# A change to a kernel

A Trainium2 kernel in raw Bass. Each change is traced through the code before it is run; then its result is given, and at the end why.

## The inputs

From the reference program:

~~~python
kernel_name = 'mk_flamingo_gated_d1_seqx_r8_79acd5'
~~~

The reference program's inputs, by name, type and shape:

~~~text
x: float32 [2, 512, 128]
ctx_1024: float32 [2, 154, 128]
g_xattn: float32 [1]
g_ffn: float32 [1]
L0_xattn_Wq: float32 [128, 128]
L0_xattn_Wk: float32 [128, 128]
L0_xattn_Wv: float32 [128, 128]
L0_xattn_Wo: float32 [128, 128]
L0_ffn_Wr: float32 [128, 8]
L0_ffn_W1: float32 [8, 128, 512]
L0_ffn_b1: float32 [8, 512]
L0_ffn_W2: float32 [8, 512, 128]
L0_ffn_b2: float32 [8, 128]
~~~

## The kernel

This version passes the check below. Parts that the changes do not touch are left out, as marked.

~~~python
from contextlib import ExitStack
import concourse.bass as bass
from concourse import mybir
F32 = mybir.dt.float32
F32R = mybir.dt.float32r
BF16 = mybir.dt.bfloat16
F16 = mybir.dt.float16
U32 = mybir.dt.uint32
ALU = mybir.AluOpType
ACT = mybir.ActivationFunctionType
AX = mybir.AxisListType
P = 128
B, S, D = 2, 512, 128
C = 154
H, HD = 16, 8
T = B * S
NT = T // P
QT = S // P
# ... lines 19 to 21 left out
E, F = 8, 512
FC = F // P
TOPK = 2
CAP = max(1, int(T * 1.25 / E))
SLOTS = TOPK * CAP
ST = -(-SLOTS // P)
STORED = E - 2
PLACES = (E * SLOTS // P + 1) * P
LAST = SLOTS - (ST - 1) * P
ROW = 132
SCALE = float(HD) ** -0.5
# ... lines 33 to 38 stand in the diff
SPLIT_FIRST = 4
ON_CHIP = 2
PICKED = 3
PRODUCTS = ((0, 0), (0, 1), (1, 0))
# ... lines 43 to 46 left out
def build(nc, x, ctxT, gx, gf, wqT, wkT, wvT, woT, wr, w1, b1T, w2, b2T, out):
    with ExitStack() as stack:
# ... lines 49 to 52 left out
        def sem(name):
            return stack.enter_context(nc.semaphore(name))
        slots = nc.dram_tensor("slots", (PLACES, ROW), F32, kind="Internal").ap()
        results = nc.dram_tensor("results", (TOPK * T, D), F32, kind="Internal").ap()
        X = sb("X", [P, NT, D])
        CT = sb("CT", [P, B, P + 4 * 32])
        WKQ = sb("WKQ", [P, 2 * D])
        WK, WQ = WKQ[:, 0:D], WKQ[:, D:2 * D]
        WV, WO = (sb(n, [P, D]) for n in ("WV", "WO"))
# ... lines 62 to 67 left out
        zeros = sb("zeros", [P, D])
        slot0 = sb("slot0", [P, ROW])
        identf = sb("identf", [P, P])
        identb = sb("identb", [P, P], BF16)
# ... lines 72 to 79 left out
        upto = sb("upto", [P, P], BF16)
        ones = sb("ones", [P, P], BF16)
# ... lines 82 to 111 left out
        p0 = p0_all[:, :].rearrange("p (t j q) -> p t j q", t=2, j=4)
# ... lines 113 to 120 left out
        attn = sb("attn", [P, QT, 2, 4 * 2 * HD])
        attnT = CT[:, :, :].rearrange("p b k -> p (b k)")
        gate = sb("gate", [P, 2])
        x1 = X
# ... lines 125 to 129 left out
        WOR = sb("WOR", [P, E])
        gated = WKQ[:, 0:D + E]
        std = sb("std", [P, NT])
        given = sb("given", [P, NT, E])
        logits = sb("logits", [P, NT, E])
        best = sb("best", [P, NT, E])
        best_at = sb("best_at", [P, NT, E], U32)
        onehot = sb("onehot", [P, NT, TOPK, E], BF16)
# ... lines 138 to 194 left out
        av = psum("av", [P, 512])
        turn = [psum(f"turn{n}", [P, 512]) for n in range(2)]
        x_in = [sem(f"x_in{b}") for b in range(B)]
        ctx_in, ctx_rep, wk_in, wv_in, wq_in, wo_in, small_in = (
            sem(n) for n in ("ctx_in", "ctx_rep", "wk_in", "wv_in", "wq_in", "wo_in", "small_in"))
# ... lines 200 to 202 left out
        consts1, consts2, consts3 = sem("consts1"), sem("consts2"), sem("consts3")
        laid = sem("laid")
        vec_step = sem("vec_step")
        var_ready, rstd_ready, xn_ready = sem("var_ready"), sem("rstd_ready"), sem("xn_ready")
# ... lines 207 to 209 left out
        kT_split, kTr_first, kTr_ready, k_ready = sem("kT_split"), sem("kTr_first"), sem("kTr_ready"), sem("k_ready")
        xnT_ps, xnT_ready, q_ps, q_high, q_ready = (
            sem(n) for n in ("xnT_ps", "xnT_ready", "q_ps", "q_high", "q_ready"))
        turn_full, turn_free = sem("turn_full"), sem("turn_free")
        pack_ready = sem("pack_ready")
        sc_full, sc_free, pv_done = sem("sc_full"), sem("sc_free"), sem("pv_done")
        masked = sem("masked")
        oT_ready = sem("oT_ready")
        w_high, w_split, w_late_split = sem("w_high"), sem("w_split"), sem("w_late_split")
        upto_cleared = sem("upto_cleared")
        cleared, zeroed = sem("cleared"), sem("zeroed")
        gate_ready = sem("gate_ready")
        rows_ready = sem("rows_ready")
        onehot_ready, slot_ready = sem("onehot_ready"), sem("slot_ready")
        centre_ready, router_ready, gated_ready = sem("centre_ready"), sem("router_ready"), sem("gated_ready")
# ... lines 225 to 230 stand in the diff
        sel_ready, rows_high, rows_split = sem("sel_ready"), sem("rows_high"), sem("rows_split")
        xs_in = [sem(f"xs_in{e}") for e in range(E)]
        xsT_high = sem("xsT_high")
# ... lines 234 to 240 left out
        choice_in = [[sem(f"choice_in{k}{h}") for h in range(2)] for k in range(TOPK)]
        fin_ready, stored = sem("fin_ready"), sem("stored")
        x_d = x.rearrange("(n p) d -> p n d", p=P)
        out_d = out.rearrange("(n p) d -> p n d", p=P)
        res_d = results.rearrange("(g p n) d -> p g n d", g=TOPK, p=P)
# ... lines 246 to 254 stand in the diff
        maxima_first = maxima_todo[:shares[0]]
        FIRST_HEADS = 6
        def maxima_beside(g, n):
            todo = maxima_todo[sum(shares[:g + 1]):sum(shares[:g + 2])]
            cut = (0, 1, 2, 3, 4, 5, None) if g else (0, 1, 2, 4, 5, 6, None)
            return todo[cut[n]:cut[n + 1]]
        FOLD = (3, 5, 7)
        turns = shares[0] * ["maximum"] + [("pack", 0)]
        for g in range(NG + 1):
# ... lines 264 to 273 stand in the diff
            h, c = divmod(t - QT, 2)
            return sc[:, 1 + h, c * (D + E):c * (D + E) + D]
        def last_logits(t):
# ... lines 277 to 283 stand in the diff
            sp.dma_start(X[:, 0:QT, :], x_d[:, 0:QT, :]).then_inc(x_in[0], 16)
            sp.dma_start(CT[:, :, 0:C], ctxT[:, :, 0:C]).then_inc(ctx_in, 16)
            sp.dma_start(CT[:, :, C:CP], ctxT[:, :, 0:CP - C]).then_inc(ctx_in, 16)
            sp.dma_start(X[:, QT:NT, :], x_d[:, QT:NT, :]).then_inc(x_in[1], 16)
            sp.dma_start(WV[:, :], wvT).then_inc(wv_in, 16)
            sp.wait_ge(zero_ready, 1)
            sp.dma_start(slots.rearrange("(p n) r -> p n r", p=P),
                         slot0[:, :].unsqueeze(1).to_broadcast([P, PLACES // P, ROW])).then_inc(laid, 16)
            def clear_table(g):
                sp.dma_start(res_d[:, g], zeros[:, :].unsqueeze(1).to_broadcast([P, NT, D])).then_inc(laid, 16)
            for g in range(TOPK):
# ... lines 295 to 299 left out
            sp.dma_start(WO[:, :], woT).then_inc(wo_in, 16)
            sp.dma_start(B2[:, :], b2T).then_inc(wo_in, 16)
            for e in range(E):
                if 2 <= e < SPLIT_FIRST:
                    sp.wait_ge(w_split, e - 1)
                if e == SPLIT_FIRST:
                    sp.wait_ge(pv_done, NG - 1)
                if e == SPLIT_FIRST + 2:
                    sp.wait_ge(pv_done, NG)
                sp.dma_start(w1_whole(e), w1[e]).then_inc(w_in[e], 16)
                sp.dma_start(w2_whole(e), w2[e].rearrange("(c p) d -> p c d", p=P)).then_inc(w_in[e], 16)
            sp.wait_ge(sent, 16 * NT * TOPK)
# ... lines 312 to 326 left out
        def _(pool):
# ... lines 328 to 349 left out
            def packing(dst, part_of):
                for pair, part in enumerate(part_of):
                    m = dst[:, part, :, :, pair, :]
                    last = pool.affine_select(out=m, in_=m, compare_op=ALU.not_equal, fill=1.0, base=0,
# ... lines 354 to 403 left out
            pool.memset(upto[:, :], 1.0).then_inc(upto_cleared, 1)
# ... lines 405 to 421 left out
            pool.iota(rows[:, :, D], pattern=[[1, NT]], base=0, channel_multiplier=NT,
                      allow_small_or_imprecise_dtypes=True).then_inc(consts3, 1)
            def split_weights(n):
# ... lines 425 to 428 left out
                last = pool.tensor_tensor(part[:, 1], w, part[:, 0], ALU.subtract)
                if n % 2:
                    last.then_inc(w_split, 1)
            def later_keys(g):
                pool.wait_ge(sc_free, 3 * g + 2)
                m = p0[:, g % 2, :, 0:P]
                pool.affine_select(out=m, in_=m, compare_op=ALU.is_ge, fill=0.0, base=0,
                                   pattern=[[0, 4], [1, P]], channel_multiplier=-1).then_inc(masked, 1)
            def send(k, t, choices=range(TOPK)):
                pool.wait_ge(slot_ready, k + 1)
                pool.wait_ge(ediff_ready, k + 1)
                pool.wait_ge(rows_ready, 1 if k == 0 else 2 + t - QT)
                for c in (TOPK * t + n for n in choices):
                    nc.gpsimd.indirect_dma_start(
# ... lines 443 to 450 stand in the diff
                    split_weights(2 * g)
                    split_weights(2 * g + 1)
                if g == SPLIT_FIRST:
                    pool.wait_ge(pool_step, steps[0])
                    pool.iota(token_row, pattern=[[1, NT], [NT, P]], base=0, channel_multiplier=0,
# ... lines 456 to 466 stand in the diff
                pool.wait_ge(index_ready, 1 if e <= ON_CHIP else 2)
                pool.wait_ge(y_ready, e + 1)
                for n in range(ST):
                    m = P if n < ST - 1 else LAST
                    nc.gpsimd.indirect_dma_start(
                        out=results, out_offset=bass.IndirectOffsetOnAxis(ap=result_of[0:m, e, n:n + 1], axis=0),
                        in_=y[0:m, e % 2, n, :], in_offset=None,
                        bounds_check=TOPK * T - 1, oob_is_err=False).then_inc(back[e % 2], 16)
        @block.scalar
        def _(act):
# ... lines 477 to 484 left out
            act.activation(kT[:, :, :], sc1[:, 0:B * CP], ACT.Copy).then_inc(kT_ready, 1)
            def turned_rows(b):
                act.wait_ge(xnT_ps, b + 1)
                act.activation(xnT[:, b, :], sc[:, b, :], ACT.Copy).then_inc(xnT_ready, 1)
            def high_queries(b):
                act.wait_ge(q_ps, b + 1)
                act.activation(qT[:, 0, b, :], (sc[:, 2, :], sc1[:, :])[b], ACT.Copy).then_inc(q_high, 1)
# ... lines 492 to 498 left out
            def place_values():
                act.wait_ge(kv_ps, 2)
                act.wait_ge(zeroed, 1)
                act.activation(v0[:, :, :, 0:HD],
                               av[:, 0:B * D].rearrange("p (b h d) -> p b h d", b=B, h=H),
                               ACT.Copy).then_inc(v_ready, 1)
                for j in range(4):
                    q = slice(32 * j, 32 * j + C1)
                    last_keys = av[q, B * D:2 * B * D].rearrange("p (b j i d) -> p b j i d", b=B, j=4, i=4)
                    act.activation(v1[q, :, :, j, 0:HD], last_keys[:, :, j], ACT.Copy).then_inc(v_ready, 1)
# ... lines 509 to 511 left out
            def pack(g):
                act.wait_ge(q_packed_ps, g + 1)
                act.activation(q_pack[:, g % 4, g // 4, :], turn[turns.index(("pack", g)) % 2][:, :],
                               ACT.Copy).then_inc(q_packed, 1)
# ... lines 516 to 518 left out
            act.activation(gate[:, :], G[:, :], ACT.Tanh).then_inc(gate_ready, 1)
            def high_weights(e):
                act.wait_ge(w_in[e], 32)
                act.activation(w1_part[:, e, 0], w1_whole(e), ACT.Copy)
                act.activation(w2_part(e)[:, 0], w2_whole(e), ACT.Copy).then_inc(w_high, 1)
            def copy_values(pair):
                act.wait_ge(pv_done, 2 * pair + 2)
                if pair >= 2:
                    act.wait_ge(turn_full, fold_use(pair - 2))
                pieces = 1 if pair < NG // 2 - 1 else 2
                for n in range(pieces):
                    q = slice(S // pieces * n, S // pieces * (n + 1))
                    act.activation(oT[:, pair % 2, q], av[:, q], ACT.Copy).then_inc(oT_ready, 1)
            def exp_of_difference(k):
                tiles = slice(*blocks[k])
                act.wait_ge(diff_ready, k + 1)
                act.wait_ge(consts3, 2)
                act.activation(rows[:, tiles, D + 1], diff[:, tiles], ACT.Exp).then_inc(ediff_ready, 1)
            for g in range(NG):
# ... lines 538 to 540 left out
                for pair in range(2):
                    heads = slice(2 * pair, 2 * pair + 2)
                    act.wait_ge(sc_full, 3 * g + pair + 1)
                    act.activation(p0[:, t, heads, :], sc[:, heads, :], ACT.Exp,
# ... lines 545 to 556 stand in the diff
                act.activation(attnT[:, q], TURNED[h][:, q], ACT.Copy).then_inc(attnT_ready, 1)
            def normalised(tiles):
                act.wait_ge(shift_ready, 1)
                for t in range(*tiles):
                    act.activation(rows[:, t, 0:D], last_x1(t), ACT.Identity, bias=shift[:, t:t + 1],
                                   scale=rstd[:, t:t + 1]).then_inc(rows_ready, 1)
            def high_of_rows(t0, t1):
                tiles = slice(t0, t1)
                act.wait_ge(rows_ready, 1 + max(0, t1 - QT))
                act.activation(rows_part[:, 0, tiles, :], rows[:, tiles, 0:D], ACT.Copy).then_inc(rows_high, 1)
            def keep_residual(h):
                act.wait_ge(x1_ps, h + 1)
                act.activation(x1[:, slice(*HALVES[h]), :], sc[:, 1 + h, 0:2 * (D + E)].rearrange(
                    "p (t c) -> p t c", t=2)[:, :, 0:D], ACT.Copy).then_inc(x1_copied, 1)
# ... lines 571 to 580 left out
            def high_rows(e):
# ... lines 582 to 584 left out
                act.activation(xsT[:, e % 2, 0, :], gathered(e), ACT.Copy).then_inc(xsT_high, 1)
# ... lines 586 to 592 left out
            act.wait_ge(wo_in, 32)
# ... lines 594 to 626 left out
            for h in range(2):
                act.wait_ge(sum_ps, h + 1)
                act.activation(sumT[:, h, :], turn[h][:, :], ACT.Copy).then_inc(sum_copied, 1)
        @block.tensor
        def _(pe):
            uses, full = [0], [0]
            occupied = [None, None]
            def bank(reader=None):
                n = uses[0] % 2
                uses[0] += 1
                if occupied[n]:
                    pe.wait_ge(*occupied[n])
                if reader is None:
                    full[0] += 1
                    reader = (turn_free, full[0])
                occupied[n] = reader
                return turn[n]
            def fill(ps, n):
# ... lines 645 to 655 stand in the diff
                          zeros[:, :].unsqueeze(1).to_broadcast([P, n, P]), start=True, stop=True,
                          skip_group_check=True)
            pe.wait_ge(ctx_in, 32)
            pe.wait_ge(wk_in, 16)
# ... lines 660 to 689 left out
            use_of = {}
            def maxima(todo):
                for b, qt, h0, nh, keys in todo:
                    ps = bank()
                    use_of["maxima", 4 * b + h0 // 4] = full[0]
                    if h0 % 4 + nh > 4:
                        use_of["maxima", 4 * b + h0 // 4 + 1] = full[0]
                    o = ps[:, 0:nh * keys].rearrange("p (h k) -> p h k", h=nh)
                    mm = pe.matmul(o, qT[:, 0, b, qt * P:qt * P + P], kTr[:, b, h0:h0 + nh, 0:keys],
                                   start=True, stop=(qt >= 2), skip_group_check=True)
                    if qt == 0:
                        mm = pe.matmul(o, identb[:, :], mask_q[:, 0:nh, :], start=False, stop=True,
                                       skip_group_check=True)
                    if qt == 1:
                        mm = pe.matmul(o[:, :, P:C], identb[:, :], mask_q[:, 0:nh, 0:C1], start=False,
                                       stop=True, skip_group_check=True)
                    mm.then_inc(turn_full, 1)
# ... lines 707 to 716 left out
            def scores(g):
                b, i = divmod(g, 4)
                pe.wait_ge(q_packed, g + 1)
                if g:
                    pe.wait_ge(sc_free, 3 * g - 1)
                for j in range(4):
                    q = slice(32 * j, 32 * j + 32)
                    mm = pe.matmul(sc[:, j, :], k_pack[q, i, b, 0:P], q_pack[q, i, b, :], start=True, stop=True,
                                   skip_group_check=True)
                    if j % 2:
                        mm.then_inc(sc_full, 1)
            def last_scores(g):
                b, i = divmod(g, 4)
                if g:
                    pe.wait_ge(sc_free, 3 * g)
                pe.matmul(sc1[:, 0:Q1], k1[:, b, i].rearrange("p j k -> p (j k)"), q_pack[:, i, b, P:S],
                          start=True, stop=False, skip_group_check=True)
                pe.matmul(sc1[:, 0:32], identb[:, :], mask_k1[:, :], start=False, stop=True,
                          skip_group_check=True).then_inc(sc_full, 1)
            def values(g):
                b, i = divmod(g, 4)
                if g and g % 2 == 0:
                    pe.wait_ge(oT_ready, g // 2)
                pe.wait_ge(sc_free, 3 * g + 3)
                pe.wait_ge(masked, g + 1)
                for j in range(4):
                    at = VW * (4 * j + i) - HD * (i % 2)
                    pe.matmul(av[32 * j:32 * j + VW, :],
                              v0[:, b].rearrange("p h d -> p (h d)")[:, at:at + VW], p0[:, g % 2, j, :],
                              start=(g % 2 == 0), stop=False, skip_group_check=True)
            def last_values(g):
                b, i = divmod(g, 4)
                at = 4 * VW * i - HD * (i % 2)
                pe.matmul(av[:, P:S], v1[:, b].rearrange("p i j d -> p (i j d)")[:, at:at + 4 * VW], p1[:, g % 2, :],
                          start=False, stop=True, skip_group_check=True).then_inc(pv_done, 1)
            def fold_parts(pair):
                pe.wait_ge(oT_ready, pair + 1)
                ps = bank()
                for t in range(QT):
# ... lines 756 to 808 stand in the diff
                    pe.wait_ge(wo_in, 32)
                    pe.wait_ge(small_in, 64)
                    pe.wait_ge(centre_ready, 1)
                    pe.transpose(ps[:, 0:D], WO[:, :], identf[:, :])
                    mm = pe.matmul(ps[:, D:D + E], centre[:, :], WR[:, :], start=True, stop=True,
                                   skip_group_check=True)
                else:
                    pe.wait_ge(router_ready, 1)
                    for t in range(QT):
                        mm = pe.matmul(ps[:, t * E:t * E + E], xnT[:, part, t * P:t * P + P], WRC, start=(t == 0),
                                       stop=True, skip_group_check=True)
                    if part == 0:
                        mm = pe.matmul(ps[:, QT * E:QT * E + E], WOT, WRC, start=False, stop=True,
                                       skip_group_check=True)
                mm.then_inc(turn_full, 1)
            def pack(g):
# ... lines 825 to 827 left out
                pe.wait_ge(turn_free, use_of["maxima", g])
                pack_maxima(i, ps).then_inc(q_packed_ps, 1)
            def project_values():
# ... lines 831 to 833 left out
                for b in range(B):
                    pe.matmul(av[:, b * D:b * D + D], CT[:, b, 0:P], WV[:, :], start=(b == 0), stop=True,
                              skip_group_check=True)
# ... lines 837 to 859 left out
            pe.wait_ge(consts3, 1)
            for g in range(NG + 1):
# ... lines 862 to 865 left out
                maxima(maxima_beside(g, 0))
                if g < NG:
                    scores(g)
                maxima(maxima_beside(g, 1))
# ... lines 870 to 872 left out
                if g < NG:
                    last_scores(g)
                if g in FOLD:
                    fold_parts(FOLD.index(g))
# ... lines 877 to 890 stand in the diff
                    values(g - 1)
                maxima(maxima_beside(g, 4))
                if 1 <= g <= NG:
                    last_values(g - 1)
# ... lines 895 to 903 stand in the diff
                ps = gathered(e)
                pe.wait_ge(sel_ready, SELECTED[e, k])
                if k == 0:
                    pe.wait_ge(sc_free, 3 * NG)
                    pe.wait_ge(oT_ready, NG // 2 + 1)
                if e == ON_CHIP:
                    pe.wait_ge(turn_free, full[0])
                for part, ready in enumerate((rows_high, rows_split)):
                    for t in range(*blocks[k]):
# ... lines 913 to 926 left out
            def add_rows(h):
                tiles = slice(*HALVES[h])
                o = sc[:, 1 + h, 0:2 * (D + E)].rearrange("p (t c) -> p t c", t=2)
                pe.wait_ge(router_ready, 3)
                pe.matmul(o[:, :, 0:D], identf[:, :], X[:, tiles, :], start=True, stop=False, skip_group_check=True)
                pe.matmul(o[:, :, D:D + E], identf[:, :], given[:, tiles, :], start=False, stop=False,
                          skip_group_check=True)
            def fold_half(h):
                pe.wait_ge(oT_ready, NG // 2 + h)
# ... lines 936 to 944 left out
            def add_attention(h):
                pe.wait_ge(attnT_ready, h + 1)
                pe.wait_ge(gated_ready, 1)
                for c in range(2):
                    q = (2 * h + c) * P
                    mm = pe.matmul(sc[:, 1 + h, c * (D + E):(c + 1) * (D + E)], attnT[:, q:q + P], gated,
                                   start=False, stop=True, skip_group_check=True)
                mm.then_inc(x1_ps, 1)
            pe.wait_ge(sc_free, 3 * NG)
# ... lines 954 to 958 left out
            turn_attention(1)
            for h in range(2):
                add_attention(h)
# ... lines 962 to 968 stand in the diff
                pe.wait_ge(xs_in[e], 16)
                if e < ON_CHIP + 2:
                    pe.wait_ge(turn_free, full[0])
                else:
                    pe.wait_ge(xsT_ready, e - 1)
                for n in range(ST):
                    m = P if n < ST - 1 else LAST
                    mm = pe.transpose(ps[:, n * P:n * P + m], xs[0:m, e, n, 0:D], identf[0:m, 0:m])
# ... lines 977 to 1059 left out
        def _(dve):
            steps, uses, banks, norms = [0], [0], [0], [0]
# ... lines 1062 to 1065 left out
            def bank():
                uses[0] += 1
                dve.wait_ge(turn_full, uses[0])
                banks[0] += 1
                return turn[(banks[0] - 1) % 2]
            def pass_bank():
                banks[0] += 1
            def statistics(tiles, src):
                for t in range(*tiles):
                    last = dve.bn_stats(stats[:, t, :], src[:, t, :])
                step(last)
                for t in range(*tiles):
                    last = dve.bn_aggr(mean_var[:, t, :], stats[:, t, :])
                step(last)
                v = mean_var[:, slice(*tiles), 1]
                dve.tensor_scalar(v, v, EPS, None, ALU.add).then_inc(var_ready, 1)
            def layernorm(tiles, src, dst, ready):
                norms[0] += 1
                dve.wait_ge(rstd_ready, norms[0])
                for t in range(*tiles):
                    last = dve.tensor_scalar(dst[:, t, 0:D], src[:, t, :], mean_var[:, t, 0:1],
                                             rstd[:, t:t + 1], ALU.subtract, ALU.mult)
                last.then_inc(ready, 1)
            def maxima(todo):
                for b, qt, h0, nh, keys in todo:
                    ps = bank()
                    dve.tensor_reduce(top[:, qt, h0:h0 + nh, 3 * HD],
                                      ps[:, 0:nh * keys].rearrange("p (h k) -> p h k", h=nh),
                                      AX.X, ALU.max).then_inc(turn_free, 1)
            def normalise(pair):
                ps = bank()[:, :].rearrange("p (n d) -> p n d", d=VW)
                step(dve.reciprocal(inv[:, pair], ps[:, :, 2 * HD:2 * HD + 2]))
                dve.tensor_tensor(attn[:, :, pair % 2].rearrange("p t (j r d) -> p t j r d", j=4, r=2),
                                  ps[:, :, 0:2 * HD].rearrange("p (t j) (r d) -> p t j r d", t=QT, r=2),
# ... lines 1100 to 1110 stand in the diff
                    dve.tensor_copy(wo_wr[:, :], ps[:, 0:D + E]).then_inc(turn_free, 1)
                    dve.wait_ge(turn_free, uses[0])
                else:
                    tiles = slice(QT * part, QT * part + QT)
                    if part == 0:
                        dve.tensor_copy(WOR[:, :], ps[:, QT * E:QT * E + E])
                    dve.tensor_tensor(given[:, tiles, :], ps[:, 0:QT * E].rearrange("p (t e) -> p t e", e=E),
                                      std[:, tiles].unsqueeze(2).to_broadcast([P, QT, E]),
# ... lines 1119 to 1141 stand in the diff
                    last = dve.max(best[:, t, :], logits[:, t, :])
                return last
            def largest_at(k):
                for t in range(*blocks[k]):
                    last = dve.max_index(best_at[:, t, :], best[:, t, :], logits[:, t, :])
                return last
            def mark(k):
                t0, t1 = blocks[k]
                n = t1 - t0
                dve.wait_ge(consts3, 2)
                dve.tensor_tensor(onehot[:, t0:t1],
                                  expert_no[:, :].unsqueeze(1).unsqueeze(2).to_broadcast([P, n, TOPK, E]),
                                  best_at[:, t0:t1, 0:TOPK].unsqueeze(3).to_broadcast([P, n, TOPK, E]),
                                  ALU.is_equal).then_inc(onehot_ready, 1)
                dve.tensor_tensor(diff[:, t0:t1], best[:, t0:t1, 1], best[:, t0:t1, 0], ALU.subtract)
            def places_of_experts(k):
                t0, t1 = blocks[k]
                n = t1 - t0
                cols = slice(TOPK * t0, TOPK * t1)
                dve.wait_ge(onehot_ready, k + 1)
                step(dve.tensor_tensor(picked[:, cols, :].rearrange("p (t k) e -> p t (k e)", k=TOPK),
                                       onehot[:, t0:t1].rearrange("p t k e -> p t (k e)"),
                                       base[:, :, :].rearrange("p k e -> p (k e)").unsqueeze(1)
# ... lines 1165 to 1171 stand in the diff
                places_of_experts(k)
            def normalise_half(h):
                n = slice(8 * h, 8 * h + 8)
                ps = FOLDED[h].rearrange("p (n d) -> p n d", d=VW)[:, n]
                dve.wait_ge(fold_ps, h + 1)
                step(dve.reciprocal(inv[:, 3, n], ps[:, :, 2 * HD:2 * HD + 2]))
                dve.tensor_tensor(attn[:, 2 * h:2 * h + 2, 1].rearrange("p t (j r d) -> p t j r d", j=4, r=2),
                                  ps[:, :, 0:2 * HD].rearrange("p (t j) (r d) -> p t j r d", t=2, r=2),
                                  inv[:, 3, n].rearrange("p (t j) r -> p t j r", t=2).unsqueeze(4)
                                  .to_broadcast([P, 2, 4, 2, HD]),
                                  ALU.mult).then_inc(attn_ready, 1)
            def choose_last():
                tiles = range(*blocks[1])
                for h, pair in enumerate(HALVES):
# ... lines 1186 to 1188 left out
                    for t in range(*pair):
                        last = dve.max(best[:, t, :], last_logits(t))
                step(last)
                for t in tiles:
                    last = dve.bn_aggr(mean_var[:, t, :], stats[:, t, :])
                step(last)
                v = mean_var[:, slice(*blocks[1]), 1]
                dve.tensor_scalar(v, v, EPS, None, ALU.add).then_inc(var_ready, 1)
                for t in tiles:
                    last = dve.max_index(best_at[:, t, :], best[:, t, :], last_logits(t))
# ... lines 1199 to 1201 left out
            def select_rows(k, e, first=0, last_one=QT, done=True):
                dve.wait_ge(slot_ready, k + 1)
                t0 = blocks[k][0] + first
                t1 = blocks[k][0] + last_one
# ... lines 1206 to 1210 left out
                last = dve.tensor_tensor(part.rearrange("p t (c s) -> p t c s", c=TOPK),
# ... lines 1212 to 1222 left out
            def scale_difference(k):
                tiles = slice(*blocks[k])
                dve.tensor_tensor(diff[:, tiles], diff[:, tiles], rstd[:, tiles], ALU.mult).then_inc(diff_ready, 1)
            def place(k):
                t0, t1 = blocks[k]
                cols = slice(TOPK * t0, TOPK * t1)
                ps = bank()
                dve.tensor_tensor(picked[:, cols, :],
                                  ps[:, 0:(t1 - t0) * TOPK * E].rearrange("p (c e) -> p c e", e=E),
                                  onehot[:, t0:t1].rearrange("p t k e -> p (t k) e"),
                                  ALU.mult).then_inc(turn_free, 1)
                dve.wait_ge(turn_free, uses[0])
                step(dve.tensor_reduce(rank[:, cols], picked[:, cols, :], AX.X, ALU.add))
                dve.tensor_scalar(over[:, cols], rank[:, cols], float(CAP), FAR, ALU.is_gt, ALU.mult)
                step(dve.tensor_tensor(first[:, cols], first[:, cols], rank[:, cols], ALU.add))
                dve.tensor_tensor(slot_f[:, cols], first[:, cols], over[:, cols], ALU.add)
                dve.tensor_tensor(slot_of[:, cols], first[:, cols], over[:, cols],
                                  ALU.add).then_inc(slot_ready, 1)
# ... lines 1241 to 1248 left out
            dve.tensor_reduce(minus_one[:, :], minus_raw[:, :, :], AX.XY, ALU.add).then_inc(minus_ready, 1)
# ... lines 1250 to 1252 left out
            dve.tensor_tensor(kTr[:, 0, 0:FIRST_HEADS],
                              kT_part[:, 0, 0, 0:C].unsqueeze(1).to_broadcast([P, FIRST_HEADS, C]),
                              head_mask[:, :, :].rearrange("p i j -> p (i j)")[:, 0:FIRST_HEADS].unsqueeze(2)
                              .to_broadcast([P, FIRST_HEADS, C]), ALU.mult).then_inc(kTr_first, 1)
            layernorm((QT, NT), X, xn, xn_ready)
# ... lines 1258 to 1260 left out
                                  ALU.subtract).then_inc(q_ready, 1)
            low_queries(0)
            dve.wait_ge(zeroed, 2)
# ... lines 1264 to 1298 stand in the diff
                    dve.wait_ge(rstd_ready, 2)
                    dve.tensor_tensor(std[:, :], mean_var[:, :, 1], rstd[:, :], ALU.mult)
                    dve.tensor_scalar(centre[:, :], identf[:, :], -1.0 / D, None, ALU.add).then_inc(centre_ready, 1)
                    dve.wait_ge(centre_ready, 1)
                if g in ROUTER:
                    router(ROUTER[g])
                if g == SPLIT_FIRST:
                    dve.wait_ge(gate_ready, 1)
                    dve.tensor_scalar(gated[:, 0:D], WO[:, :], gate[:, 0:1], None, ALU.mult)
                    dve.tensor_scalar(gated[:, D:D + E], WOR[:, :], gate[:, 0:1], None,
                                      ALU.mult).then_inc(gated_ready, 1)
# ... lines 1310 to 1313 left out
            dve.wait_ge(rstd_ready, 4)
            last_tiles = slice(*blocks[1])
            dve.scalar_tensor_tensor(shift[:, last_tiles], mean_var[:, last_tiles, 0], -1.0, rstd[:, last_tiles],
                                     ALU.mult, ALU.mult).then_inc(shift_ready, 1)
# ... lines 1318 to 1322 left out
            def results_and_weights(batch):
# ... lines 1324 to 1327 left out
                dve.tensor_tensor(result_of[:, batch, :], xs[:, batch, :, D], table_row[:, batch, :],
                                  ALU.add).then_inc(index_ready, 1)
# ... lines 1330 to 1333 left out
                dve.scalar_tensor_tensor(slot_weight[:, batch, :], share[:, 1, batch, :], gate[:, 1:2],
                                         share[:, 2, batch, :], ALU.mult, ALU.mult).then_inc(weights_ready, 1)
# ... lines 1336 to 1462 left out
~~~

## The check

Each version is built for the chip and then run in the instruction-level simulator with its race detector on. The run must end, and the outputs must be finite and agree with the reference within bounds. A version can fail by a data race, a semaphore race, a deadlock, NaN or inf, wrong values, a read of memory that it has not written, or a refusal by the build. The simulator fills memory that was never written with NaN and refuses most reads of bytes that still belong to an earlier tile.

## Change 1, to the kernel above

~~~diff
--- before.py
+++ after.py
@@ -33,6 +33,7 @@
 NEG = -1e30
 EPS = 1e-5
 FAR = 8192.0
+FINITE = 3e38
 NG = 4 * B
 VW = 32
 ONES_AT = (2 * HD, HD + 1)
@@ -225,6 +226,7 @@
         fold_ps, attn_ready, attnT_ps, attnT_ready = (
             sem(n) for n in ("fold_ps", "attn_ready", "attnT_ps", "attnT_ready"))
         x1_ps, x1_copied = sem("x1_ps"), sem("x1_copied")
+        first_turned_ps, first_turned = sem("first_turned_ps"), sem("first_turned")
         diff_ready, ediff_ready = sem("diff_ready"), sem("ediff_ready")
         sent = sem("sent")
         shift_ready = sem("shift_ready")
@@ -246,9 +248,8 @@
         NPIECES = 4
         blocks = ((0, QT), (QT, NT))
         HALVES = ((QT, QT + 2), (QT + 2, NT))
-        BESIDE = [(5, 0, 0), (6, 0, 2)]
-        BEHIND = [(5, 0, 1), (6, 0, 3)]
-        ROUTER = {2: "weights", 3: 0, 5: 1}
+        FIRST_TURNED, FIRST_PLACED = 5, 6
+        ROUTER = {2: "weights", 3: 0, 4: 1}
         maxima_todo = [(b, qt, *h) for b in range(B) for i in range(4) for qt in range(QT)
                        for h in groups_of_heads(qt) if h[0] // 4 == i]
         shares = (7, 8, 6, 6, 6, 5, 5, 1)
@@ -264,10 +265,12 @@
             turns += ["maximum" for n in (0, 1) for _ in maxima_beside(g, n)]
             turns += [("fold", FOLD.index(g))] if g in FOLD else []
             turns += ["maximum" for _ in maxima_beside(g, 2)]
-            turns += ["after" for when, _, _ in BESIDE if when == g]
+            turns += [("turned", 0)] if g == FIRST_TURNED else []
             turns += [("pack", g + 1)] if g + 1 < NG else []
-            turns += ["maximum" for n in (3, 4, 5) for _ in maxima_beside(g, n)]
-            turns += ["after" for when, _, _ in BEHIND if when == g]
+            turns += ["maximum" for _ in maxima_beside(g, 3)]
+            turns += ["added", "added"] if g == FIRST_TURNED else []
+            turns += ["placed"] if g == FIRST_PLACED else []
+            turns += ["maximum" for n in (4, 5) for _ in maxima_beside(g, n)]
             turns += ["router"] if g in ROUTER else []
         FOLDED, TURNED = (sc[:, 3, :], sc1[:, :]), (sc[:, 0, :], av[:, :])
         def last_x1(t):
@@ -277,7 +280,7 @@
             h, c = divmod(t - QT, 2)
             return sc[:, 1 + h, c * (D + E) + D:(c + 1) * (D + E)]
         def fold_use(pair):
-            return sum(t[0] != "pack" for t in turns[:turns.index(("fold", pair)) + 1])
+            return sum(t[0] not in ("pack", "turned") for t in turns[:turns.index(("fold", pair)) + 1])
         block = stack.enter_context(nc.Block())
         @block.sync
         def _(sp):
@@ -443,8 +446,8 @@
                         out=slots, out_offset=bass.IndirectOffsetOnAxis(ap=slot_of[:, c:c + 1], axis=0),
                         in_=rows[:, t, :], in_offset=None,
                         bounds_check=E * SLOTS - 1, oob_is_err=False).then_inc(sent, 16)
-            for g in range(NG):
-                if g == NG - 1:
+            for g in range(NG - 1):
+                if g == FIRST_PLACED:
                     root(blocks[0], 3)
                 later_keys(g)
                 if g < SPLIT_FIRST:
@@ -456,11 +459,9 @@
                               allow_small_or_imprecise_dtypes=True).then_inc(token_ready, 1)
             pool.wait_ge(laid, 16 * (1 + TOPK))
             pool.wait_ge(consts3, 2)
-            for t in range(QT // 2):
+            for t in range(QT):
                 send(0, t)
             root(blocks[1], 4)
-            for t in range(QT // 2, QT):
-                send(0, t)
             for t in range(QT, NT):
                 send(1, t)
             for e in range(STORED):
@@ -545,12 +546,15 @@
                                    scale=SCALE).then_inc(sc_free, 1)
                 act.wait_ge(sc_full, 3 * g + 3)
                 act.activation(p1[:, t, :], sc1[:, 0:Q1], ACT.Exp, scale=SCALE).then_inc(sc_free, 1)
+                if g == FIRST_TURNED:
+                    act.wait_ge(first_turned_ps, 1)
+                    act.activation(attnT, turn[turns.index(("turned", 0)) % 2][:, :], ACT.Copy).then_inc(first_turned, 1)
+                if g == FIRST_PLACED:
+                    exp_of_difference(0)
                 if g + 1 < NG:
                     pack(g + 1)
                 if g >= 2 and g % 2 == 0:
                     copy_values(g // 2 - 1)
-                if g == NG - 1:
-                    exp_of_difference(0)
             def copy_attention(h):
                 q = slice(2 * P * h, 2 * P * (h + 1))
                 act.wait_ge(attnT_ps, h + 1)
@@ -645,11 +649,6 @@
                 for _ in range(n):
                     pe.matmul(ps, identb[:, :], mask_q[:, :, :].rearrange("p h k -> p (h k)"), start=True, stop=True,
                               skip_group_check=True)
-            def add_zeros(ps, n):
-                for _ in range(n):
-                    pe.matmul(ps.rearrange("p (n d) -> p n d", n=2), identb[:, :],
-                              zeros[:, :].bitcast(BF16).unsqueeze(1).to_broadcast([P, 2, 2 * P]), start=False,
-                              stop=False, skip_group_check=True)
             pe.wait_ge(zero_ready, 1)
             for n in (4, 4, 2):
                 pe.matmul(sc[:, 3, 0:n * P].rearrange("p (n d) -> p n d", n=n), zeros[:, :],
@@ -756,53 +755,44 @@
                     mm = pe.transpose(ps[:, t * P:t * P + P], oT[:, pair % 2, t * P:t * P + P], identf[:, :])
                 mm.then_inc(turn_full, 1)
                 use_of["fold", pair] = full[0]
-            def post(k, n):
+            def turn_first():
+                pe.wait_ge(turn_free, use_of["fold", 1])
+                ps = bank((first_turned, 1))
+                for t in range(QT):
+                    mm = pe.transpose(ps[:, t * P:t * P + P], attn[:, t].rearrange("p n d -> p (n d)"), identf[:, :])
+                mm.then_inc(first_turned_ps, 1)
+            def project_first(h):
+                pe.wait_ge(first_turned, 1)
+                pe.wait_ge(gated_ready, 1)
+                ps = bank()
+                for c in range(2):
+                    q = (2 * h + c) * P
+                    mm = pe.matmul(ps[:, c * (D + E):(c + 1) * (D + E)], attnT[:, q:q + P], gated, start=(c == 0),
+                                   stop=True, skip_group_check=True)
+                mm.then_inc(turn_full, 1)
+            def count(k):
                 tiles = range(*blocks[k])
                 here = range(len(tiles))
-                if n == 0:
-                    pe.wait_ge(turn_free, use_of["fold", tiles[0] // QT * 2 + 1])
-                    ps = bank()
-                    for c, t in zip(here, tiles):
-                        mm = pe.transpose(ps[:, c * P:c * P + P],
-                                          attn[:, t % QT].rearrange("p n d -> p (n d)"), identf[:, :])
-                if n == 1:
-                    pe.wait_ge(turn_free, use_of[0, k])
-                    pe.wait_ge(router_ready, 2 + k)
-                    ps = bank()
-                    for c, t in zip(here, tiles):
-                        q = t % QT * P
-                        mm = pe.matmul(ps[:, c * E:c * E + E], attnT[:, q:q + P], WOR[:, :],
-                                       start=(c == 0), stop=True, skip_group_check=True)
-                if n == 2:
-                    pe.wait_ge(turn_free, use_of[0, k])
-                    pe.wait_ge(wo_in, 32)
-                    ps = bank()
-                    for c, t in zip(here, tiles):
-                        q = t % QT * P
-                        mm = pe.matmul(ps[:, c * D:c * D + D], attnT[:, q:q + P], WO[:, :],
-                                       start=(c == 0), stop=True, skip_group_check=True)
-                if n == 3:
-                    pe.wait_ge(consts3, 2)
-                    ps = bank()
-                    w = TOPK * E
-                    behind = range(tiles[0])
-                    for u in behind:
-                        pe.matmul(ps[:, 0:len(tiles) * w].rearrange("p (t c) -> p t c", c=w), ones[:, :],
-                                  onehot[:, u].rearrange("p k e -> p (k e)").unsqueeze(1)
-                                  .to_broadcast([P, len(tiles), w]), start=(u == 0), stop=False,
-                                  skip_group_check=True)
-                    pe.wait_ge(onehot_ready, k + 1)
-                    mm = pe.matmul(ps[:, 0:len(tiles) * w], upto[:, :],
-                                   onehot[:, slice(*blocks[k])].rearrange("p t k e -> p (t k e)"),
-                                   start=not behind, stop=False, skip_group_check=True)
-                    for c, u in zip(here, tiles[:-1]):
-                        later = len(tiles) - 1 - c
-                        mm = pe.matmul(ps[:, (c + 1) * w:len(tiles) * w].rearrange("p (t c) -> p t c", c=w),
-                                       ones[:, :], onehot[:, u].rearrange("p k e -> p (k e)").unsqueeze(1)
-                                       .to_broadcast([P, later, w]), start=False, stop=True,
-                                       skip_group_check=True)
+                pe.wait_ge(consts3, 2)
+                ps = bank()
+                w = TOPK * E
+                behind = range(tiles[0])
+                for u in behind:
+                    pe.matmul(ps[:, 0:len(tiles) * w].rearrange("p (t c) -> p t c", c=w), ones[:, :],
+                              onehot[:, u].rearrange("p k e -> p (k e)").unsqueeze(1)
+                              .to_broadcast([P, len(tiles), w]), start=(u == 0), stop=False,
+                              skip_group_check=True)
+                pe.wait_ge(onehot_ready, k + 1)
+                mm = pe.matmul(ps[:, 0:len(tiles) * w], upto[:, :],
+                               onehot[:, slice(*blocks[k])].rearrange("p t k e -> p (t k e)"),
+                               start=not behind, stop=False, skip_group_check=True)
+                for c, u in zip(here, tiles[:-1]):
+                    later = len(tiles) - 1 - c
+                    mm = pe.matmul(ps[:, (c + 1) * w:len(tiles) * w].rearrange("p (t c) -> p t c", c=w),
+                                   ones[:, :], onehot[:, u].rearrange("p k e -> p (k e)").unsqueeze(1)
+                                   .to_broadcast([P, later, w]), start=False, stop=True,
+                                   skip_group_check=True)
                 mm.then_inc(turn_full, 1)
-                use_of[n, k] = full[0]
             def router(part):
                 ps = bank()
                 if part == "weights":
@@ -877,14 +867,16 @@
                 maxima(maxima_beside(g, 2))
                 if g == 5:
                     fill(av[:, :], 3)
-                if g == 6:
-                    add_zeros(av[:, :], 4)
-                for when, k, n in BESIDE:
-                    if when == g:
-                        post(k, n)
+                if g == FIRST_TURNED:
+                    turn_first()
                 if g + 1 < NG:
                     pack(g + 1)
                 maxima(maxima_beside(g, 3))
+                if g == FIRST_TURNED:
+                    for h in range(2):
+                        project_first(h)
+                if g == FIRST_PLACED:
+                    count(0)
                 if g == 1:
                     pe.wait_ge(v_ready, 5)
                 if 1 <= g <= NG:
@@ -895,9 +887,6 @@
                 maxima(maxima_beside(g, 5))
                 if g == 3:
                     pe.wait_ge(k_ready, 2)
-                for when, k, n in BEHIND:
-                    if when == g:
-                        post(k, n)
                 if g in ROUTER:
                     router(ROUTER[g])
             def gather_on_chip(e, k):
@@ -962,7 +951,7 @@
             gather_on_chip(0, 0)
             gather_on_chip(1, 0)
             fill(sc[:, 3, :], 4)
-            post(1, 3)
+            count(1)
             fill(sc[:, 0, :], 8)
             def gather(e):
                 ps = turn[e % 2]
@@ -1100,11 +1089,6 @@
                                   inv[:, pair].rearrange("p (t j) r -> p t j r", t=QT).unsqueeze(4)
                                   .to_broadcast([P, QT, 4, 2, HD]),
                                   ALU.mult).then_inc(turn_free, 1)
-            def copy_turned(dst, k):
-                t0, t1 = blocks[k]
-                ps = bank()
-                dve.tensor_copy(dst[:, t0 % QT * P:t0 % QT * P + (t1 - t0) * P],
-                                ps[:, 0:(t1 - t0) * P]).then_inc(turn_free, 1)
             def router(part):
                 ps = bank()
                 if part == "weights":
@@ -1119,23 +1103,12 @@
                                       ALU.mult).then_inc(turn_free, 1)
                     dve.wait_ge(turn_free, uses[0])
                 dve.sem_inc(router_ready, 1)
-            def add_attention(k):
-                tiles = slice(*blocks[k])
-                ps = bank()
-                dve.scalar_tensor_tensor(x1[:, tiles, :].rearrange("p t d -> p (t d)"),
-                                         ps[:, 0:(tiles.stop - tiles.start) * D], gate[:, 0:1],
-                                         X[:, tiles, :].rearrange("p t d -> p (t d)"),
-                                         ALU.mult, ALU.add).then_inc(turn_free, 1)
-            def residual(k):
-                add_attention(k)
-                dve.wait_ge(turn_free, uses[0])
-                statistics(blocks[k], x1)
-            def row_logits(k):
-                t0, t1 = blocks[k]
-                ps = bank()
-                dve.wait_ge(gate_ready, 1)
-                dve.scalar_tensor_tensor(logits[:, t0:t1, :], ps[:, 0:(t1 - t0) * E].rearrange("p (t e) -> p t e", e=E),
-                                         gate[:, 0:1], given[:, t0:t1, :], ALU.mult, ALU.add).then_inc(turn_free, 1)
+            def add_first(h):
+                tiles = slice(2 * h, 2 * h + 2)
+                ps = bank()[:, 0:2 * (D + E)].rearrange("p (t c) -> p t c", t=2)
+                dve.tensor_tensor(x1[:, tiles, :], ps[:, :, 0:D], X[:, tiles, :], ALU.add)
+                dve.tensor_tensor(logits[:, tiles, :], ps[:, :, D:D + E], given[:, tiles, :],
+                                  ALU.add).then_inc(turn_free, 1)
                 dve.wait_ge(turn_free, uses[0])
             def largest(k):
                 for t in range(*blocks[k]):
@@ -1165,7 +1138,6 @@
                                        .to_broadcast([P, n, TOPK * E]), ALU.mult))
                 step(dve.tensor_reduce(first[:, cols], picked[:, cols, :], AX.X, ALU.add))
             def choose(k):
-                row_logits(k)
                 step(largest(k))
                 step(largest_at(k))
                 mark(k)
@@ -1264,35 +1236,41 @@
             maxima(maxima_first)
             pass_bank()
             low_queries(1)
-            def after(k, n):
-                if n == 0:
-                    copy_turned(attnT, k)
-                if n == 1:
-                    choose(k)
-                if n == 2:
-                    residual(k)
-                if n == 3:
-                    place(k)
+            def last_later_keys():
+                g = NG - 1
+                for pair in range(2):
+                    heads = slice(2 * pair, 2 * pair + 2)
+                    m = p0[:, g % 2, heads, 0:P]
+                    dve.wait_ge(sc_free, 3 * g + pair + 1)
+                    last = dve.scalar_tensor_tensor(m, m, FINITE, upto[:, :].unsqueeze(1).to_broadcast([P, 2, P]),
+                                                    ALU.min, ALU.mult)
+                last.then_inc(masked, 1)
             for g in range(NG + 1):
                 maxima(maxima_beside(g, 0))
                 maxima(maxima_beside(g, 1))
                 if g in FOLD:
                     normalise(FOLD.index(g))
                 maxima(maxima_beside(g, 2))
-                for when, k, n in BESIDE:
-                    if when == g:
-                        after(k, n)
+                if g == FIRST_TURNED:
+                    pass_bank()
                 if g + 1 < NG:
                     pass_bank()
-                for n in (3, 4, 5):
-                    maxima(maxima_beside(g, n))
-                for when, k, n in BEHIND:
-                    if when == g:
-                        after(k, n)
-                if g == NG - 2:
+                maxima(maxima_beside(g, 3))
+                if g == FIRST_TURNED:
+                    for h in range(2):
+                        add_first(h)
+                    statistics(blocks[0], x1)
+                maxima(maxima_beside(g, 4))
+                maxima(maxima_beside(g, 5))
+                if g == FIRST_TURNED:
+                    choose(0)
+                if g == FIRST_PLACED:
+                    dve.wait_ge(rstd_ready, 3)
+                    scale_difference(0)
                     layernorm(blocks[0], x1, rows, rows_ready)
-                    scale_difference(0)
+                    place(0)
                 if g == NG - 1:
+                    last_later_keys()
                     select_rows(0, 0)
                     low_of_rows(0, *blocks[0])
                 if g == 1:
~~~

### Trace

1. Hunks in order.
- FINITE = 3e38 is added.
- Semaphores first_turned_ps and first_turned are added.
- BESIDE/BEHIND go. FIRST_TURNED = 5 and FIRST_PLACED = 6 come in. ROUTER part 1 moves to g=4.
- The `turns` list gets ("turned", 0), two "added" and "placed". fold_use excludes "turned".
- Pool runs later_keys for g 0..6 only, with root(blocks[0], 3) at g=6. All four send(0, t) precede root 4.
- ACT copies the turned bank to attnT at g=5 and runs exp_of_difference(0) at g=6 before pack(7).
- PE drops add_zeros and post. It gains turn_first, project_first and count.
- DVE drops copy_turned, add_attention, residual and row_logits. It gains add_first and last_later_keys (p0, upto, masked), and places block 0 at g=6.

2. Do the three bank orders agree? shares has sum 44; maxima_beside(5, ·) has 5 entries, maxima_beside(6, ·) has 1, and g=7 has none.
- g=5 in PE: max0, max1, fold 1, max2, turned, pack(6), max3, added, added, then max4. DVE: the same, with pass_bank twice and add_first twice. `turns`: the same.
- g=6: the cut is (0,1,2,3,...), so only n=0 has an entry. PE does max0, pack(7), placed. DVE calls place(0) after maxima 4 and 5, which are empty. The order agrees.

3. turn_full counts: turn_first increments first_turned_ps, not turn_full, and its bank's reader is (first_turned, 1), so full[0] is untouched. fold_use leaves out "turned" to match. "placed" and "added" do increment turn_full and are counted. This agrees.

4. Can ACT and PE block each other at g=5? PE issues last_scores(5), fold 1, max2 and turn_first before pack(6). turn_first waits for fold 1's turn_free, which DVE's normalise(1) gives without waiting on ACT's g=5 copy. ACT then copies and gives first_turned 1. max3 takes the turned bank and waits exactly that. No cycle.

5. attnT occupies CT, 2 x 256 = 512 columns, the width of the bank. project_first waits first_turned 1 and gated_ready 1. gated is written by DVE at g=4 from WO and WOR; WOR comes from router(0) at g=3. ACT's later overwrite of attnT follows attnT_ps, incremented by PE work issued after project_first. The two matmuls write 272 fp32 columns in all, within the bank's 512; start only at c=0 clears the bits, and c=1 overwrites clear columns, as the Trainium skill's PSUM page describes. No fault here.

6. add_first: x1 = X, so x1 tiles get ps + X, and logits get ps columns D:D+E + given. gated already holds the gate factor, so dropping the gate scalar is right. given for block 0 was made at g=3. Each instruction has one PSUM input. The turn_free increment sits on the second, and DVE waits on it before statistics and choose. Values are sound.

7. ACT at g=6 now blocks on diff_ready 1 before pack(7). DVE's scale_difference needs rstd_ready 3, from Pool's root after var_ready 3, which statistics gives at g=5. Before it DVE needs only maxima(6, 0), whose matmul comes ahead of PE's pack(7). Pool's root needs later_keys(5), sc_free 17, given by ACT at g=5. No deadlock. place(0) then needs count(0), which waits onehot_ready 1, already made in choose(0) at g=5.

8. Does the DVE mask compute the same thing? Pool's select keeps q - p >= 0. upto is the operand used for counts up to and including a row, so it should hold 1 for p <= q; its finishing select is left out. Its readiness is covered by consts3 >= 2, waited in mark(0) and used by PE for the same table. min with 3e38 turns an overflowed inf into a finite number, so 0 times it is 0. Heads 0:2 wait sc_free 22 and heads 2:4 wait 23, matching ACT's exps at g=7. Slot 7 % 2 = 1 is disjoint from Pool's slot 0 of g=6. Data is sound.

9. What about the semaphore itself? masked is now incremented by Pool seven times (g 0..6) and by DVE once (`last.then_inc(masked, 1)`). PE's waits are `pe.wait_ge(masked, g + 1)`. Total 8, so values(7) with masked >= 8 needs both engines and cannot pass early. But values(6) waits for 7. Could DVE's increment supply it while Pool's later_keys(6) is unfinished?

10. Follow PE at its g=7 trip: scores(7) and last_scores(7) are issued before values(6).
- scores(7) waits q_packed 8 and sc_free 20.
- last_scores(7) waits sc_free 21.
- Neither waits masked 7.
- fold_parts(2) waits oT_ready 3, that is pv_done 6, from last_values(5).
So all DVE's g=7 needs can be issued while PE sits at values(6).

11. Follow ACT at g=7: it waits sc_full 22 and 23 and gives sc_free 22 and 23. Lines 538 to 540 are left out; reuse of p0 slot 1 needs last_values(5), i.e. pv_done 6, which itself rests on masked 6. Nothing printed in ACT waits for masked 7.

12. Follow DVE from g=6: rstd_ready 3 comes from Pool's root, which stands before later_keys(6) in Pool's program, so it does not order the mask. place(0) depends on count(0), issued by PE before values(5). At g=7 normalise(2) depends on fold_parts(2). Then last_later_keys waits sc_free 22 and 23 and increments masked. No edge from Pool's seventh increment reaches it.

13. Pool's later_keys(6) waits only sc_free 20, then runs its select. If Pool is late, masked goes 6 to 7 through DVE and PE's values(6) reads p0 slot 0 unmasked or half masked. Separate engines are ordered only through semaphores by the Trainium skill's overview, and nothing here supplies that. One wait can be met by two different unordered increments.

14. Remaining places: removing add_zeros takes away matmuls that added zero to av. Pool's sends wait slot_ready 1, ediff_ready 1 and rows_ready 1, all given at g=6. Moving root 4 behind sends 2 and 3 delays only rstd_ready 4.

15. Weighing: bank order, values and deadlock checks close. The open fault is masked >= 7, which Pool's seventh or DVE's single increment may satisfy. In likely timing Pool is ahead, so values may be right, but the race detector judges order, not timing. The forecast is a semaphore race on masked; the remaining doubt is an order hidden in the omitted ACT lines.

Verdict before the run: it fails with a semaphore race (chance of passing: 17 in 100).

### Result

The version failed with a semaphore race.

~~~text
SemaphoreRace: DVE (I-1930) increments semaphore 150:masked from 7 to 8 and is not ordered after PE (I-1152)'s wait for it >= 7, which can be met by Pool (I-286) (incremented it to 7) and also by this update: on hardware the wait may pass after either.
~~~

## Trying a fix

Steps 9 to 13 found this fault. DVE I-1930 takes semaphore 150:masked from 7 to 8, unordered with Pool I-286's seventh increment and with PE I-1152's wait for 7 in values(6). The repair orders DVE's increment after Pool's seventh.

~~~diff
--- before.py
+++ after.py
@@ -1239,4 +1239,5 @@
             def last_later_keys():
                 g = NG - 1
+                dve.wait_ge(masked, NG - 1)
                 for pair in range(2):
                     heads = slice(2 * pair, 2 * pair + 2)
~~~

DVE passes `masked >= 7` only after all seven Pool increments, so its own can no longer supply a count that values(6) needs; values(7) still needs 8. The wait adds no cycle: later_keys(6) needs sc_free 20 and the root before it needs var_ready 3, both given without last_later_keys. The remaining risk is a second race hidden by this one, perhaps on attnT, p0 or a turn bank in left-out lines. Chance of passing: 84 in 100.

The patched version passed the check.

The pass confirms that the wait orders DVE's increment behind Pool's seven and adds no cycle; the patched version was not run on a chip. It cures the fault, but also holds both DVE masks, on the other `p0` slot, behind Pool's seventh mask. That overlap is given up; a semaphore of DVE's own, with `values(7)` waiting for it, would keep it. The `root` wait in the forecast rests on left-out lines.

## Why change 1 failed

The message is a case of this rule: a wait for a count races with an increment that it does not count, that could help meet it and that is ordered neither after the wait nor after the increments counted. The Trainium skill's overview says that engines synchronize only through semaphores. Before the change, Pool's `range(NG)` loop made all eight increments in its own order. A chip would be exposed too: with Pool late, `values(6)` could read `p0` slot 0 before it is masked (not run).

The trace in hindsight. Step 9 raised the deciding question, and steps 10 to 13 answered it. Step 11 could not see ACT's left-out lines 538 to 540, but the `pv_done` 6 it names is waited for in printed code, by `copy_values(2)` at g = 6. Step 8 rested on the left-out filling of `upto`. The result settles the doubt of step 15: no hidden order in the omitted lines protects the wait. The pass of the patched version, which keeps the rest of the change, agrees in the simulator with the bank, deadlock and value checks of steps 2 to 8.

To carry over. When one trip of a loop's work moves to another engine, check whether its increment still goes to the shared semaphore: every earlier threshold that the new engine's increment can help reach needs that increment ordered after the wait or after the increments the wait counts, or else the new engine needs a semaphore of its own.
